# A change to a kernel

A Trainium2 kernel in Tile. Each change is traced through the code before it is run; then its result is given, and at the end why.

## The inputs

The reference program's inputs, by name, type and shape:

~~~text
L0_attn_x: float32 [16, 256, 256]
L0_attn_nu_log: float32 [32]
L0_attn_theta_log: float32 [32]
L0_attn_B_re: float32 [32, 256]
L0_attn_B_im: float32 [32, 256]
L0_attn_C_re: float32 [256, 32]
L0_attn_C_im: float32 [256, 32]
L0_attn_D: float32 [256]
L0_ffn_proj1: float32 [1024, 256]
L0_ffn_proj1_bias: float32 [1024]
L0_ffn_proj2: float32 [256, 1024]
L0_ffn_proj2_bias: float32 [256]
L0_ffn_gate_w: float32 [256, 8]
L1_attn_Wq: float32 [256, 3072]
L1_attn_Wkv_a: float32 [256, 128]
L1_attn_kv_norm_w: float32 [64]
L1_attn_Wkv_b: float32 [64, 4096]
L1_attn_Wo: float32 [2048, 256]
L1_ffn_base_w: float32 [256, 256]
L1_ffn_base_b: float32 [256]
L1_ffn_router_w: float32 [8, 256]
L1_ffn_router_b: float32 [8]
L1_ffn_lora_A: float32 [8, 256, 16]
L1_ffn_lora_B: float32 [8, 16, 256]
~~~

## The kernel

This version passes the check below. Parts that the changes do not touch are left out, as marked.

~~~python
import math
from contextlib import ExitStack
import numpy as np
import concourse.bass as bass
import concourse.tile as tile
from concourse import mybir
from concourse.masks import make_causal_mask, make_identity
from concourse._compat import with_exitstack
F32 = mybir.dt.float32
I32 = mybir.dt.int32
AF = mybir.ActivationFunctionType
ALU = mybir.AluOpType
AX = mybir.AxisListType
PSUM = bass.MemoryType.PSUM
P = 128
B, S, D = 16, 256, 256
NTOK = B * S
CH = 512
NCH = NTOK // CH
TPC = CH // P
NST = 32
FF = 1024
NFC = FF // P
NH = 16
NPAIR = NH // 2
NOPE, ROPE, VD, KVL = 128, 64, 128, 64
HR = ROPE // 2
NE, LR = 8, 16
LN_EPS = 1e-5
RMS_EPS = 1.1920928955078125e-07
LORA_SCALE = 32.0 / 16.0
BIG = 1e30
NWARM = 8
MAGIC = 12582912.0
@with_exitstack
def tile_two_layers(ctx: ExitStack, tc: tile.TileContext, d: dict, out: bass.AP):
    nc = tc.nc
    class InOrder:
        def __init__(self, engine):
            self.engine, self.last = engine, None
        def __getattr__(self, name):
            def call(*args, **kw):
                r = getattr(self.engine, name)(*args, **kw)
                if self.last is not None:
                    tc.add_manual_dep(
                        r.ins, self.last.name,
                        mybir.DependencyInfo(
                            mybir.DependencyClass.NoSync, mybir.DependencyReason.DATA
                        ),
                        reason="order",
                    )
                self.last = r.ins
                return r
            return call
    class Later:
        def __init__(self):
            self.todo, self.done, self.marks = [], 0, {}
        def mark(self, name):
            self.marks[name] = self.done + len(self.todo)
        def on(self, engine):
            later = self
            class Engine:
                def __getattr__(self, name):
                    return lambda *args, **kw: later.todo.append(
                        lambda: getattr(engine, name)(*args, **kw)
                    )
            return Engine()
        def write(self, n=None):
            if isinstance(n, str):
                n = self.marks[n] - self.done
            n = len(self.todo) if n is None else n
            for f in self.todo[:n]:
                f()
            del self.todo[:n]
            self.done += n
    pe = InOrder(nc.tensor)
    const = ctx.enter_context(tc.tile_pool(name="const", bufs=1))
    xpool = ctx.enter_context(tc.tile_pool(name="xres", bufs=1))
    w1 = ctx.enter_context(tc.tile_pool(name="w1", bufs=1))
    x_dram = d["x"].rearrange("b s d -> (b s) d")
    out_dram = out.rearrange("b s d -> (b s) d")
    X = []
    for ch in range(NCH):
        xt = xpool.tile([P, TPC, D], F32, tag=f"x{ch}", name=f"x{ch}")
        X.append(xt)
    def load_x(ch, e=nc.sync):
        e.dma_start(
            X[ch], x_dram[ch * CH : (ch + 1) * CH, :].rearrange("(j p) e -> p j e", p=P)
        )
    ident = const.tile([P, P], F32, tag="ident", name="ident")
    make_identity(nc, ident)
    mhalf = const.tile([P, TPC], F32, tag="mhalf", name="mhalf")
    nc.gpsimd.memset(mhalf, -0.5)
    phalf = const.tile([P, 1], F32, tag="phalf", name="phalf")
    nc.gpsimd.memset(phalf, 0.5)
    halfpi = const.tile([P, 1], F32, tag="halfpi", name="halfpi")
    nc.gpsimd.memset(halfpi, math.pi / 2)
    rot_q = const.tile([P, 2, S], F32, tag="rot_q", name="rot_q")
    kmask = const.tile([P, 32], F32, tag="kmask", name="kmask")
    rope_k = const.tile([P, 3, TPC, HR], F32, tag="rope_k", name="rope_k")
    desc = const.tile([P, TPC, NE], F32, tag="desc", name="desc")
    wlat = w1.tile([P, 2, NH, KVL], F32, tag="wlat", name="wlat")
    wrope = w1.tile([P, 2, NH // 4, 2, 4, HR], F32, tag="wrope", name="wrope")
    wkva = w1.tile([P, 2, P], F32, tag="wkva", name="wkva")
    wout = w1.tile([P, NPAIR, D], F32, tag="wout", name="wout")
    wmid = w1.tile([P, 2, P + NE], F32, tag="wmid", name="wmid")
    wbase = w1.tile([P, 2, D], F32, tag="wbase", name="wbase")
    wlb = w1.tile([P, D], F32, tag="wlb", name="wlb")
    bb_bc = w1.tile([P, D], F32, tag="bb_bc", name="bb_bc")
    rb_bc = w1.tile([P, NE], F32, tag="rb_bc", name="rb_bc")
    kvw_bc = w1.tile([P, KVL], F32, tag="kvw_bc", name="kvw_bc")
    def spread_rope(wraw, g):
        for c in range(2):
            for r in range(2):
                g.tensor_copy(
                    wrope[:, c, :, r, :, :],
                    wraw[c][:, :, HR * r : HR * r + HR].rearrange("p (g h) f -> p g h f", h=4),
                )
# ... lines 119 to 134 left out
    def layer_norm(pool, src, dst, tag, v=nc.vector, g=nc.gpsimd, between=None):
        st = pool.tile([P, TPC, 6], F32, tag="ln_st", name=f"st_{tag}")
        mv = pool.tile([P, TPC, 2], F32, tag="ln_mv", name=f"mv_{tag}")
        ve = pool.tile([P, TPC], F32, tag="ln_ve", name=f"ve_{tag}")
        rs = pool.tile([P, TPC], F32, tag="ln_rs", name=f"rs_{tag}")
# ... lines 140 to 152 left out
    def transpose_rows(psum, ptag, src, dst, tag, a=nc.scalar, v=nc.vector):
        for c in range(2):
            ps = psum.tile([P, CH], F32, tag=ptag, name=f"tp_{tag}_{c}")
            for j in range(TPC):
                pe.transpose(
                    ps[:, j * P : (j + 1) * P], src[:, j, c * P : (c + 1) * P], ident
                )
            if c == 0:
                a.copy(dst[:, c, :], ps)
            else:
                v.tensor_copy(dst[:, c, :], ps)
    def bc(ap, n):
        return ap.unsqueeze(1).to_broadcast([ap.shape[0], n, ap.shape[1]])
    def bc_in(ap, n):
        return ap.unsqueeze(2).to_broadcast([ap.shape[0], ap.shape[1], n])
    sm1 = ctx.enter_context(tc.tile_pool(name="sm1", bufs=2))
    x1 = ctx.enter_context(tc.tile_pool(name="x1", bufs=2))
    ak = ctx.enter_context(tc.tile_pool(name="ak1", bufs=2))
    qm = ctx.enter_context(tc.tile_pool(name="qm1", bufs=2))
    qr = ctx.enter_context(tc.tile_pool(name="qr1", bufs=1))
    qp = ctx.enter_context(tc.tile_pool(name="q1", bufs=2))
# ... lines 174 to 178 left out
    def m1(name, shape):
        return place["pool"].tile(shape, F32, tag=place["tag"], name=name)
# ... lines 181 to 185 left out
    def norm_begin(ch, ve=ve, gp=gp):
        k = chunks[ch]
        st = sm1.tile([P, TPC, 6], F32, tag="ln_st", name=f"st_1_{ch}")
        k.mv = sm1.tile([P, TPC, 2], F32, tag="ln_mv", name=f"mv_1_{ch}")
        v = sm1.tile([P, TPC], F32, tag="ln_ve", name=f"ve_1_{ch}")
        k.rs = sm1.tile([P, TPC], F32, tag="ln_rs", name=f"rs_1_{ch}")
        for j in range(TPC):
            ve.bn_stats(st[:, j, :], X[ch][:, j, :])
        for j in range(TPC):
            ve.bn_aggr(k.mv[:, j, :], st[:, j, :])
        ve.tensor_scalar(v, k.mv[:, :, 1], LN_EPS, None, ALU.add)
        gp.tensor_tensor(k.rs, v, mhalf, ALU.pow)
    def norm_end(ch):
        k = chunks[ch]
        k.xn = x1.tile([P, TPC, D], F32, tag="xn", name=f"xn1_{ch}", bufs=1)
        for j in range(TPC):
            ve.tensor_scalar(
                k.xn[:, j, :], X[ch][:, j, :], k.mv[:, j, 0:1], k.rs[:, j : j + 1],
                ALU.subtract, ALU.mult,
            )
    def transpose_chunk(ch):
        k = chunks[ch]
        k.xnT = x1.tile([P, 2, CH], F32, tag="xnT", name=f"xnT1_{ch}")
        for c in range(2):
            ps = m1(f"tp_1_{ch}_{c}", [P, CH])
            for j in range(TPC):
                pe.transpose(ps[:, j * P : (j + 1) * P], k.xn[:, j, c * P : (c + 1) * P], ident)
            ac.copy(k.xnT[:, c, :], ps)
    def kv_begin(ch):
# ... lines 215 to 222 left out
        k.row = ak.tile([P, TPC, P], F32, tag="row", name=f"row_{ch}")
        k.tmp = tmp = ak.tile([P, 3, TPC, KVL], F32, tag="tmp", name=f"tmp_{ch}", bufs=1)
        sq, ra, rb = tmp[:, 0], tmp[:, 1], tmp[:, 2]
        ss = sm1.tile([P, TPC], F32, tag="ss", name=f"ss_{ch}")
        k.rk = sm1.tile([P, TPC], F32, tag="rk", name=f"rk_{ch}")
# ... lines 228 to 238 left out
    def kv_end(ch):
        k = chunks[ch]
        sq = k.tmp[:, 0]
        ve.tensor_tensor(sq, k.pkv[:, :, 0:KVL], bc_in(k.rk, KVL), ALU.mult)
        ve.tensor_tensor(k.row[:, :, 0:KVL], sq, bc(kvw_bc, TPC), ALU.mult)
    def key_chunk(ch):
        k = chunks[ch]
        pk = m1(f"pk_{ch}", [P, CH])
        for j in range(TPC):
            pe.transpose(pk[:, j * P : (j + 1) * P], k.row[:, j, :], ident)
        k.kT = ak.tile([P, CH], F32, tag="kT", name=f"kT_{ch}")
        ac.copy(k.kT, pk)
    def router_chunk(ch):
        k = chunks[ch]
        lg = sm1.tile([P, TPC, NE], F32, tag="lg", name=f"lg_{ch}")
        mid = ak.tile([P, TPC, P], F32, tag="tmp", name=f"mid_{ch}", bufs=1)
# ... lines 255 to 267 left out
        def t3(name):
            return sm1.tile([P, TPC, NE], F32, tag=name, name=f"{name}_{ch}")
        def t2(name):
            return sm1.tile([P, TPC], F32, tag=name, name=f"{name}_{ch}")
        def first_max(l, n, between=None):
            m, fm, eq, oh = t2(f"m{n}"), t2(f"fm{n}"), t3(f"eq{n}"), t3(f"oh{n}")
            ve.tensor_reduce(m, l, AX.X, ALU.max)
            if between:
                between(m)
            ve.tensor_tensor(eq, l, bc_in(m, NE), ALU.is_equal)
            ve.tensor_tensor(eq, eq, desc, ALU.mult)
            ve.tensor_reduce(fm, eq, AX.X, ALU.max)
            ve.tensor_tensor(oh, desc, bc_in(fm, NE), ALU.is_equal)
            return m, oh
        ex = t3("ex")
        def exps(m):
            ve.tensor_tensor(ex, lg, bc_in(m, NE), ALU.subtract)
            ac.activation(ex, ex, AF.Exp)
# ... lines 286 to 300 left out
    G = 4
    NG = NH // G
    NQ = S // 32
    SCALE = 1.0 / math.sqrt(NOPE + ROPE)
# ... lines 305 to 307 left out
    def query_mm(n, t):
        q = groups[n]
        ch, g = divmod(n, NG)
        k = chunks[ch]
        if t == 0:
            q.qg = qp.tile([P, CH // 32, G, 32], F32, tag="qg", name=f"qg_{n}")
            q.rot = qr.tile([P, 2, CH], F32, tag="qrot", name=f"qrot_{n}")
            q.mul, q.ps = [None, None], [None] * 4
        q.ps[t] = ps = m1(f"pq_{n}_{t}", [P, CH])
        for c in range(2):
            if t < 2:
                w = wrope[:, c, g, t, :, :].rearrange("p h f -> p (h f)")
            else:
                h0 = g * G + 2 * (t - 2)
                w = wlat[:, c, h0 : h0 + 2, :]
            pe.matmul(ps, w, k.xnT[:, c, :], start=(c == 0), stop=(c == 1))
    def query_mul(n, t):
        q = groups[n]
        q.mul[t] = m = qm.tile([P, 2, CH], F32, tag="qmul", name=f"qmul_{n}_{t}")
        for r in range(2):
            ve.tensor_tensor(
                m[:, r, :].rearrange("p (b s) -> p b s", b=2),
                q.ps[t].rearrange("p (b s) -> p b s", b=2),
                bc(rot_q[:, r, :], 2), ALU.mult,
            )
    def query_lat(n, t):
        q = groups[n]
        for hh in range(2):
            ac.mul(
                q.qg[0:64, :, 2 * (t - 2) + hh, :],
                q.ps[t][64 * hh : 64 * hh + 64, :].rearrange("p (a q) -> p a q", q=32), SCALE,
            )
    def query_rot(n):
        q = groups[n]
        m0, m1_ = q.mul
        gp.tensor_tensor(q.rot[:, 0, :], m0[:, 0, :], m1_[:, 1, :], ALU.subtract)
        gp.tensor_tensor(q.rot[:, 1, :], m1_[:, 0, :], m0[:, 1, :], ALU.add)
    def query_move(n):
        q = groups[n]
        for r in range(2):
            for h in range(G):
                sp.dma_start(
                    q.qg[64 + 32 * r : 96 + 32 * r, :, h, :],
                    q.rot[32 * h : 32 * h + 32, r, :].rearrange("p (a q) -> p a q", q=32),
                )
    with ExitStack() as l0:
        w0 = l0.enter_context(tc.tile_pool(name="w0", bufs=1))
        sm = l0.enter_context(tc.tile_pool(name="sm0", bufs=3))
        a2 = l0.enter_context(tc.tile_pool(name="a0", bufs=2))
        hpool = l0.enter_context(tc.tile_pool(name="h0", bufs=10))
        banks_r = l0.enter_context(tc.tile_pool(name="ps0r", bufs=1, space=PSUM))
        banks_f = l0.enter_context(tc.tile_pool(name="ps0f", bufs=1, space=PSUM))
        def bank_of(shape, tag, name):
            pool = banks_f if tag[0] == "f" else banks_r
            return pool.tile(shape, F32, tag=tag, name=name)
        class Ring:
            def __init__(self, *names):
                self.names, self.n = names, 0
            def tile(self, shape, dtype, tag, name):
                self.n += 1
                return bank_of(shape, self.names[(self.n - 1) % len(self.names)], name)
        FIRST = 3
# ... lines 370 to 372 left out
        wraw = [qm.tile([P, NH, ROPE], F32, tag="qmul", name=f"wraw{c}") for c in range(2)]
        p1T = w0.tile([P, 2, FF], F32, tag="p1T", name="p1T")
        p2T = w0.tile([P, NFC, D], F32, tag="p2T", name="p2T")
        b1 = w0.tile([P, NFC], F32, tag="b1", name="b1")
        b2_bc = w0.tile([P, D], F32, tag="b2_bc", name="b2_bc")
        d_bc = w0.tile([P, D], F32, tag="d_bc", name="d_bc")
        bst = w0.tile([P, D], F32, tag="bst", name="bst")
        cst = w0.tile([P, D], F32, tag="cst", name="cst")
        sgn = w0.tile([P, 3], F32, tag="sgn", name="sgn")
        par = w0.tile([P, 2], F32, tag="par", name="par")
# ... lines 383 to 386 left out
        def load_p1(e, f0, f1):
            e.dma_start(p1T[:, :, f0:f1], p1d[:, :, f0:f1])
# ... lines 389 to 403 left out
        for ch in range(2, NCH):
            load_x(ch)
        load_layer1(wraw)
        def norm0(ch, between=None):
            xn = a2.tile([P, TPC, D], F32, tag="xn", name=f"xn0_{ch}")
            layer_norm(sm, X[ch], xn, f"0_{ch}", v0, g0, between)
            return xn
        def turn0(ch, xn):
            xnT = a2.tile([P, 2, CH], F32, tag="xnT", name=f"xnT0_{ch}")
            if ch == 1:
                transpose_rows(ps_mm, "mm", xn, xnT, f"0_{ch}", a0, v0)
            else:
                transpose_rows(ps_mm, "mm", xn, xnT, f"0_{ch}")
            return xnT
# ... lines 418 to 421 left out
        def exp_of(x, n, tag):
            t = [w0.tile([P, n], F32, tag=f"e{tag}{i}", name=f"e{tag}{i}") for i in range(5)]
            ki = w0.tile([P, n], I32, tag=f"e{tag}k", name=f"e{tag}k")
# ... lines 425 to 442 left out
        def tiny(name, n=1):
            return w0.tile([P, n], F32, tag=name, name=name)
# ... lines 445 to 477 left out
        bT = w0.tile([P, 2, 2 * NST], F32, tag="bT", name="bT")
        bsc = w0.tile([P, D], F32, tag="bsc", name="bsc")
        pv.tensor_scalar(bsc[0 : 2 * NST, :], bst[0 : 2 * NST, :], gs[0 : 2 * NST], None, ALU.mult)
        later.mark("gain")
        rot = w0.tile([P, 8, 2], F32, tag="rot", name="rot")
        u = tiny("u")
        f = tiny("f")
        def unit(k):
            c, s = rot[:, k, 0:1], rot[:, k, 1:2]
            pv.tensor_tensor(u, c, c, ALU.mult)
            pv.scalar_tensor_tensor(f, s, s, u, ALU.mult, ALU.add)
            pv.tensor_scalar(f, f, -0.5, 1.5, ALU.mult, ALU.add)
            pv.tensor_scalar(rot[:, k, :], rot[:, k, :], f, None, ALU.mult)
# ... lines 491 to 500 left out
        ct = w0.tile([P, S], F32, tag="ct", name="ct")
        stb = w0.tile([P, S], F32, tag="stb", name="stb")
        dtmp = w0.tile([P, 2, S // 2], F32, tag="dtmp", name="dtmp")
# ... lines 504 to 516 left out
        sns = w0.tile([P, S], F32, tag="sns", name="sns")
        pv.tensor_scalar(sns, stb, sgn[:, 1:2], -1.0, ALU.mult, ALU.mult)
        decay = w0.tile([P, S], F32, tag="decay", name="decay")
# ... lines 520 to 522 left out
        def turn_b():
            psb = ps_mm.tile([P, 2, 2 * NST], F32, tag="mm", name="psb")
            for c in range(2):
                pe.transpose(
                    psb[:, c, :], bsc[0 : 2 * NST, c * P : (c + 1) * P], ident[0 : 2 * NST, 0 : 2 * NST]
                )
            a0.copy(bT, psb)
        csc = w0.tile([P, D], F32, tag="csc", name="csc")
        pv.tensor_scalar(csc, cst, sgn[:, 1:2], None, ALU.mult)
        HG = 4
        folds = {}
        def fold_load(g):
            hs = slice(g * HG, (g + 1) * HG)
            big = qp.tile([P, 2, HG, D], F32, tag="qg", name=f"wqn_wo{g}")
            small = qm.tile([P, 2, HG, KVL], F32, tag="qmul", name=f"wkb_wvb{g}")
            wqn, wo, wkb, wvb = big[:, 0], big[:, 1], small[:, 0], small[:, 1]
            nc.sync.dma_start(wqn, d["wq_nopeT"][hs].rearrange("h p e -> p h e"))
            nc.sync.dma_start(wkb, d["wkb_T"][:, hs, :])
            nc.sync.dma_start(wvb, d["wvb_T"][:, hs, :])
            nc.sync.dma_start(
                wo, d["Wo"][g * HG * P : (g + 1) * HG * P, :].rearrange("(h p) e -> p h e", p=P)
            )
            folds[g] = wqn, wo, wkb, wvb
        def fold_keys(g, ring, v):
            wqn, wo, wkb, wvb = folds[g]
            hs = slice(g * HG, (g + 1) * HG)
            psq = ring.tile([P, 2, HG // 2, 2, KVL], F32, tag="mm", name=f"psq{g}")
            for h in range(HG):
                for c in range(2):
                    pe.matmul(
                        psq[:, c, h // 2, h % 2, :], wqn[:, h, c * P : (c + 1) * P],
                        wkb[:, h, :], start=True, stop=True,
                    )
            v.tensor_copy(wlat[:, :, hs, :], psq.rearrange("p c a b f -> p c (a b) f"))
        def fold_values(g, ring, a):
            wqn, wo, wkb, wvb = folds[g]
            prs = slice(g * HG // 2, (g + 1) * HG // 2)
            pso = ring.tile([P, HG // 2, D], F32, tag="mm", name=f"pso{g}")
            for h in range(HG):
                pe.matmul(
                    pso[64 * (h % 2) : 64 * (h % 2) + 64, h // 2, :], wvb[:, h, :],
                    wo[:, h, :], start=True, stop=True,
                )
            a.copy(wout[:, prs, :], pso)
        def fold_heads(g):
            fold_load(g)
            fold_keys(g, ps_mm, nc.vector)
            fold_values(g, ps_mm, nc.scalar)
        def hidden(ch, xnT, hT, n=NFC):
            for fc in range(len(hT), len(hT) + n):
                ph = ps_mm.tile([P, CH], F32, tag="mm", name=f"ph_{ch}_{fc}")
                for c in range(2):
                    pe.matmul(
                        ph, p1T[:, c, fc * P : (fc + 1) * P], xnT[:, c, :],
                        start=(c == 0), stop=(c == 1),
                    )
                ht = hpool.tile([P, CH], F32, tag="hT", name=f"hT_{ch}_{fc}")
                a0.activation(ht, ph, AF.Gelu, bias=b1[:, fc : fc + 1])
                hT.append(ht)
            return hT
        def swapped(dst, src):
            for b in range(2):
                for r in range(2):
                    i, o = 64 * b + 32 * (1 - r), 64 * b + 32 * r
                    v0.tensor_tensor(
                        dst[o : o + 32, :], src[i : i + 32, :], sns[i : i + 32, :], ALU.mult
                    )
        def recur_mm(ch, xnT, ring):
            pb = ring.tile([P, S], F32, tag="mm", name=f"pb_{ch}")
            for c in range(2):
                for b in range(2):
                    pe.matmul(
                        pb[64 * b : 64 * b + 64, :], bT[:, c, :],
                        xnT[:, c, b * S : (b + 1) * S], start=(c == 0), stop=(c == 1),
                    )
            return pb
        def recur_in(ch, pb):
            v = a2.tile([P, S], F32, tag="v", name=f"v_{ch}")
            w = a2.tile([P, S], F32, tag="w", name=f"w_{ch}")
            v0.tensor_tensor(v, pb, ct, ALU.mult)
            swapped(w, pb)
            return v, w
        def recur_scan(ch, v, w, ve, ge):
            ge.tensor_tensor(v, v, w, ALU.add)
            g = a2.tile([P, S], F32, tag="g", name=f"g_{ch}")
            ve.tensor_tensor_scan(g, decay, v, 0.0, ALU.mult, ALU.add)
            return g
        def recur_out(ch, g, w, ve, ge):
            swapped(w, g)
            h = a2.tile([P, S], F32, tag="hs", name=f"hs_{ch}")
            ve.tensor_tensor(h, g, ct, ALU.mult)
            ge.tensor_tensor(h, h, w, ALU.subtract)
            return h
        def recur(ch, xnT):
            v, w = recur_in(ch, recur_mm(ch, xnT, ps_mm))
            g = recur_scan(ch, v, w, nc.vector, nc.gpsimd)
            return recur_out(ch, g, w, nc.vector, nc.gpsimd)
        def mix_mm(ch, jp, hT, e):
            pf = ps_f.tile([P, 2, D], F32, tag="pf", name=f"pf_{ch}_{jp}")
            for fc in range(NFC):
                for j2 in range(2):
                    cols = slice((2 * jp + j2) * P, (2 * jp + j2 + 1) * P)
                    e.matmul(
                        pf[:, j2, :], hT[fc][:, cols], p2T[:, fc, :],
                        start=(fc == 0 and j2 == 0), stop=(fc == NFC - 1),
                        skip_group_check=True,
                    )
            return pf
        def mix(ch, jp, hT, silu=True, v=nc.vector, a=nc.scalar):
            pf = mix_mm(ch, jp, hT, pe)
            zf = a2.tile([P, 2, D], F32, tag="zf", name=f"zf_{ch}_{jp}", bufs=3)
            v.tensor_tensor(zf, pf, bc(b2_bc, 2), ALU.add)
            if ch and silu:
                a.activation(zf, zf, AF.Silu)
            return zf
        def direct(ch, xn, g=nc.gpsimd):
            t = a2.tile([P, TPC, D], F32, tag="dx", name=f"dx_{ch}")
            dx = [t[:, 2 * b : 2 * b + 2, :] for b in range(2)]
            for b in range(2):
                g.tensor_tensor(dx[b], xn[:, 2 * b : 2 * b + 2, :], bc(d_bc, 2), ALU.mult)
            return dx if ch < FIRST or ch == NCH - 1 else t
        def outs(ch, h, dx, v=nc.vector, ring=ps_y):
            py = [
                ring.tile([P, 2, D], F32, tag="py", name=f"py_{ch}_{b}") for b in range(2)
# ... lines 647 to 656 left out
        def finish0(ch, jp, dx, zf, e=nc.gpsimd):
            js = slice(2 * jp, 2 * jp + 2)
            e.tensor_tensor(dx[jp], dx[jp], zf, ALU.mult)
            e.tensor_tensor(X[ch][:, js, :], X[ch][:, js, :], dx[jp], ALU.add)
        FH, DH = FF // 2, D // 2
# ... lines 662 to 665 left out
        def a1(r, c):
            return p1T[:, c, FH * r : FH * (r + 1)]
        def b2(k, n):
            return p2T[:, 4 * k : 4 * k + 4, DH * n : DH * (n + 1)]
        def fast_weights1():
            w12 = x1.tile([P, 2, FH], F32, tag="xnT", name="w12")
            w56 = x1.tile([P, 2, FH], F32, tag="xn", name="w56", bufs=1)
            fw.w = {1: w12[:, 0], 2: w12[:, 1], 5: w56[:, 0], 6: w56[:, 1]}
            fw.w[7] = ak.tile([P, FH], F32, tag="kT", name="w7")
# ... lines 675 to 681 left out
            x36 = ak.tile([P, 2, S], F32, tag="row", name="x36")
            x417 = ak.tile([P, 3, S], F32, tag="tmp", name="x417", bufs=1)
            fw.x = {3: x36[:, 0], 4: x417[:, 0], 1: x417[:, 1]}
            fw.x6 = [x36[:, 1], w0.tile([P, S], F32, tag="bst", name="x6")]
            fw.x7 = [x417[:, 2], w0.tile([P, S], F32, tag="bsc", name="x7")]
            misc = qr.tile([P, 2, CH], F32, tag="qrot", name="misc")
            fw.f = misc[:, 0, :].rearrange("p (i s) -> p i s", i=2)
            fw.db = misc[:, 1, 0:DH]
        def fast_weights2():
            t12 = x1.tile([P, 2, 4, DH], F32, tag="xnT", name="t12")
            fw.t = {1: t12[:, 0], 2: t12[:, 1]}
            fw.t[3] = ak.tile([P, 4, DH], F32, tag="row", name="t3")
            fw.t[4] = ak.tile([P, 4, DH], F32, tag="kT", name="t4")
            g = g0
            g.tensor_tensor(fw.t[1], b2(0, 1), b2(0, 0), ALU.subtract)
            g.tensor_tensor(fw.t[2], b2(1, 1), fw.t[1], ALU.subtract)
            g.tensor_tensor(fw.t[4], fw.t[2], b2(1, 0), ALU.subtract)
            g.tensor_tensor(fw.t[3], b2(1, 1), b2(0, 1), ALU.subtract)
            g.tensor_tensor(fw.db, b2_bc[:, DH:D], b2_bc[:, 0:DH], ALU.subtract)
        def fast_tokens(ch, xnT, which, ps=None):
            b = lambda c, t: xnT[:, c, S * t : S * (t + 1)]
            p = lambda c, t: b(c, t) if ps is None else ps[:, S * t : S * (t + 1)]
            x = {**fw.x, 6: fw.x6[ch % 2], 7: fw.x7[ch % 2]}
            how = {
                4: (p(1, 0), b(0, 0), ALU.subtract), 3: (b(0, 1), p(1, 1), ALU.subtract),
                1: (b(0, 0), p(1, 1), ALU.add), 6: (p(0, 0), b(0, 1), ALU.add),
                7: (p(1, 0), b(1, 1), ALU.add),
            }
            for m in which:
                v0.tensor_tensor(x[m], *how[m])
        steps = {}
        def hid(q, bank, m, first):
            for ii in range(2):
                fc = 2 * q.h + ii
                pe.matmul(
                    bank[:, ii, :], fw.w[m][:, fc * P : (fc + 1) * P], q.xs[m],
                    start=first and ii == 0, stop=m not in (3, 4), skip_group_check=True,
                )
        def hid_a(t, xnT):
# ... lines 721 to 728 left out
            c4 = hpool.tile([P, 2, S], F32, tag="hT", name=f"c4_{t}")
# ... lines 730 to 734 left out
        def gelu(q, k, a, src):
            for ii in range(2):
                fc = 4 * k + 2 * q.h + ii
                a0.activation(a[:, ii, :], src[:, ii, :], AF.Gelu, bias=b1[:, fc : fc + 1])
        def hid_c(t):
            q = steps[t]
            hid(q, q.r[0], 5, False)
            hid(q, q.r[1], 2, False)
            for n, key in ((0, (1, 0)), (1, (0, 1))):
                q.a[key] = a = hpool.tile([P, 2, S], F32, tag="hT", name=f"a{key[0]}{key[1]}_{t}")
                gelu(q, key[1], a, q.r[n])
        def hid_e(t):
            q = steps[t]
            hid(q, q.r[1], 6, False)
            hid(q, q.r[0], 7, False)
            q.a[1, 1] = hpool.tile([P, 2, S], F32, tag="hT", name=f"a11_{t}")
            for n, key in ((1, (1, 1)), (0, (0, 0))):
                v0.tensor_tensor(q.a[key], fw.f, q.r[n], ALU.subtract)
                gelu(q, key[1], q.a[key], q.a[key])
        def sums(t, part=3):
            q = steps[t]
            a = q.a
            if part & 2:
                q.s = {n: hpool.tile([P, 2, S], F32, tag="hT", name=f"s{n}_{t}") for n in (1, 2)}
                g0.tensor_tensor(q.s[1], a[1, 0], a[1, 1], ALU.add)
                g0.tensor_tensor(a[1, 0], a[0, 0], a[1, 0], ALU.subtract)
                q.s[3] = a[1, 0]
            if part & 1:
                g0.tensor_tensor(q.s[2], q.s[1], a[0, 0], ALU.subtract)
        def sum4(t):
            q = steps[t]
            g0.tensor_tensor(q.a[0, 1], q.a[0, 1], q.s[2], ALU.subtract)
            q.s[4] = q.a[0, 1]
        def out_bank(ch, n):
            return bank_of([P, 2, 2, DH], f"f{n}", f"f{n}_{ch}")
        def prod(q, bank, z, left, right, first=False):
            for ii in range(2):
                for j2 in range(2):
                    pe.matmul(
                        bank[:, z, j2, :], left[:, ii, j2 * P : (j2 + 1) * P],
                        right[:, 2 * q.h + ii, :],
                        start=first and q.h == 0 and ii == 0 and j2 == 0,
                        stop=q.h == 1 and ii == 1, skip_group_check=True,
                    )
        outs_of = {}
        def out_a(t):
            q = steps[t]
            if q.h == 0:
                outs_of[t // 2] = [out_bank(t // 2, n) for n in range(3)]
            f = outs_of[t // 2]
            prod(q, f[0], 0, q.a[0, 1], b2(1, 0), True)
            prod(q, f[0], 1, q.a[0, 0], b2(0, 0))
            prod(q, f[1], 0, q.a[1, 1], fw.t[4], True)
        def out_b(t):
            q, f = steps[t], outs_of[t // 2]
            prod(q, f[2], 0, q.s[1], fw.t[1], True)
            prod(q, f[2], 1, q.s[3], fw.t[3])
        def out_c(t):
            q, f = steps[t], outs_of[t // 2]
            if q.h == 0:
                f.append(out_bank(t // 2, 3))
            prod(q, f[3], 0, q.s[2], fw.t[2], True)
            prod(q, f[3], 1, q.s[4], b2(1, 1))
        class Out:
            pass
        def zf_early(ch):
            o, f = Out(), outs_of[ch]
            o.dx = [fw.dx[ch][:, 2 * b : 2 * b + 2, :] for b in range(2)]
            o.z = [
                a2.tile([P, 2, D], F32, tag="zf", name=f"zf_{ch}_{t}", bufs=3) for t in range(2)
            ]
            o.u = w0.tile([P, 2, DH], F32, tag="dtmp", name=f"u_{ch}")
            o.u3 = w0.tile([P, 2, DH], F32, tag="stb", name=f"u3_{ch}")
            o.p5 = w0.tile([P, 2, DH], F32, tag="cst", name=f"p5_{ch}")
# ... lines 809 to 812 left out
        def zf_mid(ch, o):
            f = outs_of[ch]
            v0.tensor_tensor(o.u, o.u, f[3][:, 0], ALU.add)
            v0.tensor_tensor(o.u3, o.u, f[2][:, 1], ALU.add)
            v0.tensor_tensor(o.z[1][:, :, 0:DH], o.u3, f[1][:, 0], ALU.subtract)
        def zf_late(ch, o, e):
            e.tensor_tensor(o.u, o.u, o.p5, ALU.add)
            e.tensor_tensor(o.z[1][:, :, DH:D], o.u3, o.p5, ALU.add)
        def zf_last(ch, o):
            f = outs_of[ch]
            v0.tensor_tensor(o.z[0][:, :, DH:D], o.u, f[3][:, 1], ALU.add)
        X_RING = Ring("x")
        XF_RING = Ring("x", "f3")
        class Norm:
            pass
        def norm_stats(ch):
            n = Norm()
            st = sm.tile([P, TPC, 6], F32, tag="ln_st", name=f"st_0_{ch}")
            mv = sm.tile([P, TPC, 2], F32, tag="ln_mv", name=f"mv_0_{ch}")
            ve = sm.tile([P, TPC], F32, tag="ln_ve", name=f"ve_0_{ch}")
            n.rs = sm.tile([P, TPC], F32, tag="ln_rs", name=f"rs_0_{ch}")
            n.nm = w0.tile([P, TPC], F32, tag="nm0", name=f"nm_0_{ch}")
# ... lines 835 to 842 left out
        def norm_rows(ch, n):
            xn = a2.tile([P, TPC, D], F32, tag="xn", name=f"xn0_{ch}")
            for j in range(TPC):
                a0.activation(xn[:, j, :], X[ch][:, j, :], AF.Identity, bias=n.nm[:, j : j + 1])
                a0.activation(xn[:, j, :], xn[:, j, :], AF.Copy, scale=n.rs[:, j : j + 1])
            return xn
        def middle(ch, xn, xnT, norm2, fill, out1):
# ... lines 850 to 855 left out
            xn2 = norm_rows(ch + 1, norm2)
            out_a(t - 1) if prev else fill.write(8)
            v, w = recur_in(ch, recur_mm(ch, xnT, X_RING))
            hid_c(t)
            out_b(t - 1) if prev else fill.write(4)
            g = recur_scan(ch, v, w, v0, g0)
            if prev:
# ... lines 863 to 865 left out
            xnT2 = a2.tile([P, 2, CH], F32, tag="xnT", name=f"xnT0_{ch + 1}")
            def turn_half(c):
                ps = X_RING.tile([P, CH], F32, tag="mm", name=f"tp_0_{ch + 1}_{c}")
                for j in range(TPC):
                    pe.transpose(
                        ps[:, j * P : (j + 1) * P], xn2[:, j, c * P : (c + 1) * P], ident
                    )
                a0.copy(xnT2[:, c, :], ps)
                return ps
# ... lines 875 to 882 left out
            else:
                fill.write()
                o = out1
                o.z.append(a2.tile([P, 2, D], F32, tag="zf", name=f"zf_{ch - 1}_1", bufs=3))
# ... lines 887 to 905 left out
            sum4(t - 1)
            norm3 = norm_stats(ch + 2) if more else None
            outs(ch, h, [dx[:, 2 * b : 2 * b + 2, :] for b in range(2)], v0, XF_RING)
            finish0(ch - 1, 0, o.dx, o.z[0], g0)
# ... lines 910 to 912 left out
        def start():
            xn = a2.tile([P, TPC, D], F32, tag="xn", name="xn0_0")
            xnT = a2.tile([P, 2, CH], F32, tag="xnT", name="xnT0_0")
            st = sm.tile([P, TPC, 6], F32, tag="ln_st", name="st_0_0")
            mv = sm.tile([P, TPC, 2], F32, tag="ln_mv", name="mv_0_0")
            ve = sm.tile([P, TPC], F32, tag="ln_ve", name="ve_0_0")
            rs = sm.tile([P, TPC], F32, tag="ln_rs", name="rs_0_0")
            hT = [hpool.tile([P, CH], F32, tag="hT", name=f"hT_0_{fc}") for fc in range(NFC)]
            X0 = X[0]
            def warm():
                ps = ps_mm.tile([P, CH], F32, tag="mm", name="warm")
                for z in range(NWARM):
                    pe.matmul(ps[:, 0:P], ident, ident, start=True, stop=True)
            def stats(js):
                for j in js:
                    v0.bn_stats(st[:, j, :], X0[:, j, :])
                    v0.bn_aggr(mv[:, j, :], st[:, j, :])
                if js[-1] % 2:
                    z = slice(js[-1] - 1, js[-1] + 1)
                    v0.tensor_scalar(ve[:, z], mv[:, z, 1], LN_EPS, None, ALU.add)
                    g0.tensor_tensor(rs[:, z], ve[:, z], mhalf[:, z], ALU.pow)
            def apply(js):
                for j in js:
                    v0.tensor_scalar(
                        xn[:, j, :], X0[:, j, :], mv[:, j, 0:1], rs[:, j : j + 1],
                        ALU.subtract, ALU.mult,
                    )
            def turn(js):
                ps = ps_mm.tile([P, 2, 2 * P], F32, tag="mm", name=f"tp_0_0_{js[0]}")
                for c in range(2):
                    for j2, j in enumerate(js):
                        pe.transpose(
                            ps[:, c, j2 * P : (j2 + 1) * P], xn[:, j, c * P : (c + 1) * P], ident
                        )
                return ps
            def keep(js, ps):
                v0.tensor_copy(xnT[:, :, js[0] * P : (js[1] + 1) * P], ps)
            def hide(js, f0, f1):
                z = slice(js[0] * P, (js[1] + 1) * P)
                for fc in range(f0, f1):
                    ph = ps_mm.tile([P, 2 * P], F32, tag="mm", name=f"ph_0_{fc}_{js[0]}")
                    for c in range(2):
                        pe.matmul(
                            ph, p1T[:, c, fc * P : (fc + 1) * P], xnT[:, c, z],
                            start=(c == 0), stop=(c == 1),
                        )
                    a0.activation(hT[fc][:, z], ph, AF.Gelu, bias=b1[:, fc : fc + 1])
# ... lines 960 to 1019 left out
        for ch in range(FIRST, NCH - 1):
            xn, xnT, norm2, o = middle(ch, xn, xnT, norm2, fill, o)
        ch = NCH - 1
# ... lines 1023 to 1049 left out
        g = a2.tile([P, S], F32, tag="g", name=f"g_{ch}")
# ... lines 1051 to 1062 left out
        query_rot(0)
        query_move(0)
        for jp in range(2):
            finish0(ch - 1, jp, z6.dx, z6.z[jp], v0)
# ... lines 1067 to 1074 left out
        query_mul(1, 0)
        query_mm(1, 1)
        query_mul(1, 1)
        finish0(ch, 1, dx, zf, g0)
        query_rot(1)
        query_mm(1, 2)
        query_lat(1, 2)
    place.update(
        pool=ctx.enter_context(tc.tile_pool(name="ps_m1", bufs=5, space=PSUM)), tag="m1"
    )
    ps_sc = ctx.enter_context(tc.tile_pool(name="ps_sc", bufs=3, space=PSUM))
    a2 = ctx.enter_context(tc.tile_pool(name="a1", bufs=2))
    pp = ctx.enter_context(tc.tile_pool(name="p1", bufs=2))
    fix = ctx.enter_context(tc.tile_pool(name="fix1", bufs=1))
    dp = ctx.enter_context(tc.tile_pool(name="far1", bufs=3, space=bass.MemoryType.DRAM))
    def mid_chunk(ch):
        k = chunks[ch]
        pmT = m1(f"pmT_{ch}", [P, CH])
        for j in range(TPC):
            pe.transpose(pmT[:, j * P : (j + 1) * P], k.mg[:, j, :], ident)
        k.mT = a2.tile([P, CH], F32, tag="mT", name=f"mT_{ch}", bufs=1)
        ac.copy(k.mT, pmT)
    def gate_begin(ch, jp):
        k = chunks[ch]
        if jp == 0:
            k.g2 = a2.tile([P, TPC, D], F32, tag="g2", name=f"g2_{ch}")
        pg = m1(f"pg_{ch}_{jp}", [P, 2, D])
        for j2 in range(2):
            cols = slice((2 * jp + j2) * P, (2 * jp + j2 + 1) * P)
            for c in range(2):
                pe.matmul(
                    pg[:, j2, :], k.xnT[:, c, cols], wbase[:, c, :],
                    start=(c == 0), stop=False,
                )
            pe.matmul(pg[:, j2, :], k.mT[:, cols], wlb, start=False, stop=True)
        k.h = a2.tile([P, 2, D], F32, tag="h", name=f"h_{ch}_{jp}", bufs=1)
        ve.scalar_tensor_tensor(k.h, pg, 0.5, bc(bb_bc, 2), ALU.mult, ALU.add)
        ac.activation(k.g2[:, 2 * jp : 2 * jp + 2, :], k.h, AF.Tanh)
    def gate_end(ch, jp):
        k = chunks[ch]
        g = k.g2[:, 2 * jp : 2 * jp + 2, :]
        ve.scalar_tensor_tensor(g, g, 1.0, k.h, ALU.add, ALU.mult)
    PACK = (((7, 0), (6, 256)), ((5, 0), (4, 192), (3, 384)), ((2, 0), (1, 96), (0, 192)))
    WID = [P if a < 4 else S for a in range(NQ)]
    OFF = [sum(WID[:a]) for a in range(NQ)]
    nc.gpsimd.memset(kmask, 0.0)
    for h in range(G):
        nc.gpsimd.affine_select(
            out=kmask[32 * h : 32 * h + 32, :], in_=kmask[32 * h : 32 * h + 32, :],
            compare_op=ALU.is_ge, fill=-BIG, base=0, pattern=[[-1, 32]], channel_multiplier=1,
        )
    NPR = 2
    prs = [fix.tile([P, sum(WID)], F32, tag=f"pr{n}", name=f"pr{n}") for n in range(NPR)]
    for t in prs:
        for a in range(NQ):
            w = 32 * (a + 1)
            if w < WID[a]:
                gp.memset(t[:, OFF[a] + w : OFF[a] + WID[a]], 0.0)
    class Unit:
        def __init__(self, i):
            self.i = i
            self.ch, r = divmod(i, 2 * NG)
            self.g, self.b = divmod(r, 2)
            self.n = f"{self.ch}_{self.g}_{self.b}"
            self.pr = prs[i % NPR]
    def score_pack(u, pi):
        k, b, pack = chunks[u.ch], u.b, PACK[pi]
        if pi == 0:
            u.nm = sm1.tile([P, NQ], F32, tag="nm", name=f"nm_{u.n}", bufs=3)
            u.sr = sm1.tile([P, NQ], F32, tag="sr", name=f"sr_{u.n}", bufs=3)
        qg = groups[u.i // 2].qg
        sc = ps_sc.tile([P, CH], F32, tag="sc", name=f"sc_{u.n}_{pi}")
        for a, o in pack:
            pe.matmul(
                sc[:, o : o + 32 * (a + 1)], qg[:, b * NQ + a, :, :].rearrange("p h q -> p (h q)"),
                k.kT[:, b * S : b * S + 32 * (a + 1)], start=True, stop=True,
            )
        ends = [o + 32 * (a + 1) for a, o in pack]
        step = ends[1] - ends[0]
        n = len(pack)
        assert ends == [ends[0] + step * z for z in range(n)]
        if ends[0] - 32 + step * n <= CH:
            diag = sc[:, ends[0] - 32 : ends[0] - 32 + step * n].rearrange("p (n s) -> p n s", n=n)[:, :, 0:32]
        else:
            diag = sc[:, ends[0] - step : ends[-1]].rearrange("p (n s) -> p n s", n=n)[:, :, step - 32 : step]
        ve.tensor_tensor(diag, diag, bc(kmask, n), ALU.add)
        for a, o in pack:
            ve.tensor_reduce(
                u.nm[:, a : a + 1], sc[:, o : o + 32 * (a + 1)], AX.X, ALU.max, negate=True
            )
        for a, o in pack:
            w = 32 * (a + 1)
            ac.activation(
                u.pr[:, OFF[a] : OFF[a] + w], sc[:, o : o + w], AF.Exp,
                bias=u.nm[:, a : a + 1], accum_out=u.sr[:, a : a + 1],
            )
    def normalise(u, packs):
        blocks = [a for pi in packs for a, _ in PACK[pi]]
        lo, hi = min(blocks), max(blocks) + 1
        ve.reciprocal(u.sr[:, lo:hi], u.sr[:, lo:hi])
        for a in blocks:
            v = u.pr[:, OFF[a] : OFF[a] + 32 * (a + 1)]
            gp.tensor_scalar(v, v, u.sr[:, a : a + 1], 1.0, ALU.mult, ALU.mult)
    THIRDS = ((0, 0), (4, 0), (4, 4))
    def turn(u, z):
        if z == 1:
            u.turned = pp.tile([P, 4, 3, P], F32, tag="turned", name=f"turned_{u.n}", bufs=2)
        a0, k0 = THIRDS[z]
        o, w = OFF[a0], WID[a0]
        ve.transpose(
            u.turned[:, :, z, :].rearrange("p k (a q) -> p a k q", q=32),
            u.pr[:, o : o + 4 * w].rearrange("p (a k s) -> p a k s", a=4, s=32)[
                :, :, k0 : k0 + 4, :
            ],
        )
    def send(u):
        u.far = dp.tile([4, 32, G, 3, P], F32, tag="far", name=f"far_{u.n}", bufs=3)
        for h in range(G):
            sp.dma_start(
                u.far[:, :, h, :, :].rearrange("k s z q -> s k z q"),
                u.turned[32 * h : 32 * h + 32, :, :, :],
            )
    def new_pT(u):
        u.pT = pp.tile([P, G, 3, P], F32, tag="pT", name=f"pT_{u.n}", bufs=4)
    def fetch(u):
        new_pT(u)
        sp.dma_start(u.pT, u.far.rearrange("k s h z q -> (k s) h z q"))
    def turn_here(u, z):
        if z == 1:
            new_pT(u)
        a0, k0 = THIRDS[z]
        pt = m1(f"pt_{u.n}_{z}", [P, CH])
        for y in range(4):
            o = OFF[a0] + y * WID[a0] + 32 * k0
            pe.transpose(pt[:, y * P : (y + 1) * P], u.pr[:, o : o + P], ident)
        for y, e in ((0, ac.copy), (2, ve.tensor_copy)):
            e(
                u.pT[:, :, z, 32 * y : 32 * y + 64].rearrange("p h (a q) -> p a h q", q=32),
                pt[:, y * P : (y + 2) * P].rearrange("p (a h q) -> p a h q", a=2, h=G),
            )
    def values(u, e=None):
        k, b = chunks[u.ch], u.b
        av = m1(f"av_{u.n}", [P, 2, S])
        for p2 in range(2):
            for kb in range(2):
                for hh in range(2):
                    h = 2 * p2 + hh
                    pe.matmul(
                        av[64 * hh : 64 * hh + 64, p2, P * kb : S].rearrange(
                            "p (z s) -> p z s", s=P
                        ),
                        k.row[:, 2 * b + kb, 0:KVL],
                        u.pT[:, h, 2:3, :] if kb else u.pT[:, h, 0:2, :],
                        start=(kb == 0), stop=(kb == 1),
                    )
        if b == 0:
            k.attT.append(a2.tile([P, 2, CH], F32, tag="attT", name=f"attT_{u.n}", bufs=6))
        (e or ac.copy)(k.attT[u.g][:, :, b * S : (b + 1) * S], av)
    def finish_mm(ch, j, p0, p1):
        k = chunks[ch]
        if p0 == 0:
            if ch == NCH - 1 and j < 3:
                k.po[j] = ps_sc.tile([P, CH], F32, tag="sc", name=f"po_{ch}_{j}")
            else:
                k.po[j] = m1(f"po_{ch}_{j}", [P, CH])
        for p in range(p0, p1):
            pe.matmul(
                k.po[j][:, 0:D], k.attT[p // 2][:, p % 2, j * P : (j + 1) * P], wout[:, p, :],
                start=(p == 0), stop=(p == NPAIR - 1),
            )
    def finish_out(ch, j, last=False):
        k = chunks[ch]
        tag, bufs = (("o", 2), ("o", 2), ("h", 1), ("tmp", 1))[j if last else 0]
        o = a2.tile([P, D], F32, tag=tag, name=f"o_{ch}_{j}", bufs=bufs)
        ve.tensor_tensor(o, k.po[j][:, 0:D], k.g2[:, j, :], ALU.mult)
        (ve if last else gp).tensor_tensor(o, o, X[ch][:, j, :], ALU.add)
        t0 = ch * CH + j * P
        (sp if last else gp).dma_start(out_dram[t0 : t0 + P, :], o)
    PER = 2 * NG
    LAST = NCH * PER
    FINISH = (3, 4, 5, 7)
    units = [Unit(i) for i in range(LAST)]
    for i in range(LAST):
        ch, r = divmod(i, PER)
        odd = i % 2 == 1
        u, w = units[i], units[i - 1] if i else None
        here = w is not None and w.i >= LAST - 2
        n = (i + 3) // 2 if odd else (i + 2) // 2
        n = n if n < len(groups) else None
        more = ch + 1 < NCH
        last = ch - 1 if ch and r in FINISH else None
        if 2 <= i:
            fetch(units[i - 2])
        score_pack(u, 0)
        if w:
            normalise(w, (2,))
        if r == 1:
            gate_end(ch, 0)
        if r == 2:
            gate_end(ch, 1)
            if more and ch:
                norm_end(ch + 1)
        if r == 5 and more:
            kv_end(ch + 1)
        if w:
            for z in (1, 2):
                turn_here(w, z) if here else turn(w, z)
        if r == 0:
            mid_chunk(ch)
        if r == 7 and more:
            key_chunk(ch + 1)
        if n is not None:
            query_mm(n, 0 if odd else 3)
            if not odd:
                query_lat(n, 3)
        score_pack(u, 1)
        if odd and n is not None:
            query_mm(n, 1)
            query_mul(n, 0)
        if w:
            if here:
                turn_here(w, 0)
            else:
                turn(w, 0)
                send(w)
        if not odd:
            if n is not None:
                query_move(n)
            if i >= 4:
                values(units[i - 4])
                values(units[i - 3])
        score_pack(u, 2)
        normalise(u, (0, 1))
        if odd and n is not None:
            query_mm(n, 2)
            query_mul(n, 1)
            query_rot(n)
            query_lat(n, 2)
        if r < 2:
            gate_begin(ch, r)
        if r == 0 and more and ch:
            norm_begin(ch + 1)
        if r == 2 and more:
            transpose_chunk(ch + 1)
        if r == 4 and more:
            kv_begin(ch + 1)
        if r == 6 and more:
            router_chunk(ch + 1)
        if last is not None:
            j = FINISH.index(r)
            finish_mm(last, j, 0, NPAIR)
            finish_out(last, j)
    ch = NCH - 1
    u0, u1 = units[LAST - 2], units[LAST - 1]
    normalise(u1, (2,))
    turn_here(u1, 1)
    turn_here(u1, 2)
    values(units[LAST - 4])
    values(units[LAST - 3], ve.tensor_copy)
    values(u0)
    turn_here(u1, 0)
    for j in range(TPC):
        finish_mm(ch, j, 0, 6)
    values(u1, ve.tensor_copy)
    for j in range(TPC):
        finish_mm(ch, j, 6, NPAIR)
        finish_out(ch, j, last=True)
def _layout(v):
    def deint(w):
        return w[..., 0::2], w[..., 1::2]
    cat = np.concatenate
    a = {"x": v["L0_attn_x"]}
    a["par"] = np.stack([np.tile(v["L0_attn_nu_log"], 4), np.tile(v["L0_attn_theta_log"], 4)], 1)
    br, bi = v["L0_attn_B_re"], v["L0_attn_B_im"]
    a["B_stack"] = cat([br, bi, bi, br], 0)
    cr, ci = v["L0_attn_C_re"].T, v["L0_attn_C_im"].T
    a["C_stack"] = np.stack([cat([cr, ci, cr, ci], 0), cat([ci, cr, ci, cr], 0)], 0)
    a["D"] = v["L0_attn_D"]
    a["proj1T"] = v["L0_ffn_proj1"].T
    a["proj1_b"] = v["L0_ffn_proj1_bias"].reshape(NFC, P).T
    a["proj2T"] = v["L0_ffn_proj2"].T
    a["proj2_b"] = v["L0_ffn_proj2_bias"]
    wq = v["L1_attn_Wq"].reshape(D, NH, NOPE + ROPE)
    a["wq_nopeT"] = wq[:, :, :NOPE].transpose(1, 2, 0)
    r1, r2 = deint(wq[:, :, NOPE:])
    a["wq_rope"] = cat([r1, r2], 2)
    sw = cat([r2, r1], 2)
    a["wq_swap"] = cat([sw[:, 1::2], sw[:, 0::2]], 2)
    wa = v["L1_attn_Wkv_a"]
    a["wkv_a"] = cat([wa[:, :KVL], *deint(wa[:, KVL:])], 1)
    a["kv_norm_w"] = v["L1_attn_kv_norm_w"]
    wb = v["L1_attn_Wkv_b"].reshape(KVL, NH, NOPE + VD)
    a["wkb_T"] = wb[:, :, :NOPE].transpose(2, 1, 0)
    a["wvb_T"] = wb[:, :, NOPE:].transpose(2, 1, 0)
    a["Wo"] = v["L1_attn_Wo"]
    a["base_wT"] = v["L1_ffn_base_w"].T
    a["base_b"] = v["L1_ffn_base_b"]
    a["w_mid"] = cat([v["L1_ffn_lora_A"].transpose(1, 0, 2).reshape(D, NE * LR), v["L1_ffn_router_w"].T], 1)
    a["router_b"] = v["L1_ffn_router_b"]
    a["lora_B"] = v["L1_ffn_lora_B"].reshape(NE * LR, D)
    f4 = np.float32
    sg = np.ones((P, 3), f4)
    sg[96:128, 0] = -1.0
    sg[32:64, 1] = sg[96:128, 1] = -1.0
    sg[:, 2] = -1.0
    a["signs"] = sg
    freqs = (1.0 / f4(10000.0) ** (np.arange(0, ROPE, 2, dtype=f4) / f4(ROPE))).astype(f4)
    ang = np.arange(S, dtype=f4)[:, None] * freqs[None, :]
    cos, sin = np.cos(ang).astype(f4), np.sin(ang).astype(f4)
    scale = f4(1.0 / math.sqrt(NOPE + ROPE))
    one = np.ones((KVL, S), f4)
    cc, ss = cat([cos.T, cos.T], 0), cat([-sin.T, sin.T], 0)
    a["rope_q"] = np.stack([cat([one, cc], 0), cat([cc, one], 0), cat([ss, ss], 0)], 1) * scale
    rk = np.stack([cos, -sin, sin], 0).reshape(3, S // P, P, HR)
    a["rope_k"] = np.tile(rk, (1, TPC * P // S, 1, 1)).transpose(2, 0, 1, 3)
    a["desc"] = np.broadcast_to(np.arange(NE, 0, -1, dtype=f4), (P, TPC, NE))
    return {n: np.ascontiguousarray(z) for n, z in a.items()}
def kernel(**inputs):
    import concourse.bacc as _bacc
    from concourse.bass_utils import run_bass_kernel_spmd as _run
    nc = _bacc.Bacc("TRN2", target_bir_lowering=False, num_devices=1)
    laid = _layout({n: np.asarray(z) for n, z in inputs.items()})
    arrays, args = {}, {}
    for name, a in laid.items():
        arrays[f"in_{name}_dram"] = a
        args[name] = nc.dram_tensor(
            f"in_{name}_dram", a.shape, mybir.dt.from_np(a.dtype), kind="ExternalInput"
        ).ap()
    out = nc.dram_tensor("out_0_dram", (B, S, D), F32, kind="ExternalOutput").ap()
    with tile.TileContext(nc) as tc:
        tile_two_layers(tc, args, out)
    r = _run(nc, [arrays], core_ids=[0])
    return r.results[0]["out_0_dram"]
~~~

## The check

Each version is built for the chip and then run in the instruction-level simulator with its race detector on. The run must end, and the outputs must be finite and agree with the reference within bounds. A version can fail by a data race, a semaphore race, a deadlock, NaN or inf, wrong values, a read of memory that it has not written, or a refusal by the build. The simulator fills memory that was never written with NaN and refuses most reads of bytes that still belong to an earlier tile. Tile gives a tile its slot at its first write; tiles of one tag take their slots in the order in which the code first writes them, while other ready work may be reordered; a deadlock over slots is found when the kernel is built. The race detector takes semaphore waits and drains, with what follows from them, as order. Queue order serves between TensorE's matmuls and transposes, except in the row-tile case below; on another engine it does not order a compute instruction's write after an earlier compute instruction's read, whatever the distance. It also counts as data races, when nothing orders them, two engines on one PSUM bank and 32-partition quadrant, reads included; two matmuls from different row tiles of one tiling mode into one bank and quadrant; and two Pool instructions in which different Q7 cores both read or both write the same 16 partitions, the cores being counted from each operand's start partition. A wait on an engine's compute instruction covers its earlier compute instructions. Most reads of SBUF or PSUM bytes last written under another tensor's name are refused, padding included.

## Change 1, to the kernel above

~~~diff
--- before.py
+++ after.py
@@ -1276,6 +1276,10 @@
                 norm_end(ch + 1)
         if r == 5 and more:
             kv_end(ch + 1)
+        if i == LAST - 1:
+            finish_mm(last, 3, 0, NPAIR)
+            finish_out(last, 3)
+            last = None
         if w:
             for z in (1, 2):
                 turn_here(w, z) if here else turn(w, z)
@@ -1291,6 +1295,8 @@
         if odd and n is not None:
             query_mm(n, 1)
             query_mul(n, 0)
+        if i == 2:
+            query_move(n)
         if w:
             if here:
                 turn_here(w, 0)
@@ -1298,7 +1304,7 @@
                 turn(w, 0)
                 send(w)
         if not odd:
-            if n is not None:
+            if n is not None and i > 2:
                 query_move(n)
             if i >= 4:
                 values(units[i - 4])
@@ -1327,14 +1333,16 @@
     ch = NCH - 1
     u0, u1 = units[LAST - 2], units[LAST - 1]
     normalise(u1, (2,))
+    finish_mm(ch, 0, 0, 4)
+    values(units[LAST - 4])
+    finish_mm(ch, 1, 0, 4)
     turn_here(u1, 1)
     turn_here(u1, 2)
-    values(units[LAST - 4])
     values(units[LAST - 3], ve.tensor_copy)
     values(u0)
     turn_here(u1, 0)
     for j in range(TPC):
-        finish_mm(ch, j, 0, 6)
+        finish_mm(ch, j, 4 if j < 2 else 0, 6)
     values(u1, ve.tensor_copy)
     for j in range(TPC):
         finish_mm(ch, j, 6, NPAIR)
~~~

### Trace

1. The diff, hunk by hunk.
 - Hunk 1: for `i == LAST - 1`, `finish_mm(last, 3, 0, NPAIR)` and `finish_out(last, 3)` move up, before the turns. This touches the `m1` PSUM tag, the `o` tag and an output DMA.
 - Hunk 2: `if i == 2: query_move(n)` is added before `turn(w, 0)` and `send(w)`. It touches sp DMAs from `qrot` to `qg`.
 - Hunk 3: the later call is now guarded by `n is not None and i > 2`.
 - Hunk 4: in the tail, `finish_mm(ch, 0, 0, 4)` and `finish_mm(ch, 1, 0, 4)` run early around `values(units[LAST - 4])`. The later loop starts at `4 if j < 2 else 0`. This touches the `sc` PSUM tag and `attT`.

2. Hunk 1. `LAST` = 8·8 = 64, so i = 63, ch = 7, r = 7. `FINISH = (3, 4, 5, 7)` contains 7, so `last` = 6 and `FINISH.index(7)` = 3, which matches the literal 3. Are all four `attT` tiles of chunk 6 ready? Its units are 48 to 55. `values(units[i - 4])` and `values(units[i - 3])` at i = 58 cover 54 and 55, five trips earlier. In `m1`, `po_6_3` now comes before `pt_62_1`, and its reader `finish_out` is written directly after it, so the slot is freed without needing a later tile. `last = None` stops a second call. Closed.

3. Hunk 2, i = 2. n = (2+2)//2 = 2. Are the sources of `query_move(2)` ready? At i = 1, n = (1+3)//2 = 2, and that trip writes `query_mm(n, 0)`, `query_mul(n, 0)`, `query_mm(n, 1)`, `query_mm(n, 2)`, `query_mul(n, 1)`, `query_rot(n)` and `query_lat(n, 2)`. So `qrot_2` is complete in program order, and Tile makes the DMA wait for it. `qg_2` takes the slot of `qg_0`, whose last reader is `score_pack(u, 2)` of unit 1, written before `query_lat(2, 2)`. The DMAs now precede `send(units[1])` on sp, but `fetch(units[1])` comes only at i = 3. No cycle arises here.

4. Hunk 3: which even trips does `i > 2` drop? Both i = 2, replaced by hunk 2, and i = 0. At i = 0, n = (0+2)//2 = 1 and `groups` reaches at least that far, since `query_mm(1, 2)` ran in layer 0. The old code therefore called `query_move(1)` at i = 0. The new code calls it neither at `if i == 2` (n = 2 there) nor at i = 4 (n = 3).

5. Could `query_move(1)` be made elsewhere? The layer 0 tail shows `query_move(0)`, then `query_mul(1, 0)`, `query_mm(1, 1)`, `query_mul(1, 1)`, `query_rot(1)`, `query_mm(1, 2)`, `query_lat(1, 2)`, and the block ends. The left-out lines 1067 to 1074 precede `query_mul(1, 1)` and `query_rot(1)`, which write the data to be moved. No printed line after `query_rot(1)` moves group 1.

6. What then fills `qg_1`? `query_lat(1, 2)` and `query_lat(1, 3)` write only `q.qg[0:64, ...]`. Partitions 64 to 127 come only from `q.qg[64 + 32 * r : 96 + 32 * r, :, h, :]` in `query_move`. Their reader at i = 2 is `score_pack(units[2], 0)`, with `groups[2 // 2].qg` = `qg_1`. Its matmul takes `qg[:, b * NQ + a, :, :]`, all 128 partitions, so half the operand was never written under that tensor.

7. What do those bytes hold? Pool `q1`, tag `qg`, bufs 2, is also used by `wqn_wo{g}` of shape [P, 2, 4, 256] = 2048 floats per partition, the size of `qg` at 16·4·32 = 2048. Whichever fold tiles were loaded left bytes under another name; a slot never loaded holds bytes never written. Either way the read is refused, not merely numerically wrong. Tile waits only on writers that exist, and none exists for these rows, so no build cycle follows. `qrot_1` merely loses a reader, and its single slot passes to `qrot_2` after its writes.

8. Hunk 4. `finish_mm(7, 0, 0, 4)` reads `attT[0]` and `attT[1]`, units 56 to 59; the last two were done at i = 62. `po_7_0` and `po_7_1` take `sc` tiles, distinct banks, so their open groups do not share `has_written` bits; the Trainium skill's PSUM page says a first matmul clears the whole bank on the quadrants written. The resumed calls, p = 4 and 5, read `attT[2]`, completed by `values(units[LAST - 3], ...)`. With p0 = 4 no new tile is taken, and `po_7_2` is the third `sc` slot. Closed.

9. Weighing. Hunks 1, 2 and 4 hold up. The guard in hunk 3 also removes the move for group 1 at i = 0, on every schedule. The first symptom expected is unit 2's score matmul reading partitions 64 to 127 of `qg_1`, bytes that still belong to an earlier tile or were never written. The forecast is a refused read.

Verdict before the run: it reads memory that it has not written, or goes out of bounds (chance of passing: 2 in 100).

### Result

The version read memory that it had not written, or went out of bounds.

~~~text
RuntimeError: Attempt to read data for sbuf tensor qg_1_2228 (id: 328) accessed memory that's potentially conflicting with
  - wqn_wo3_893 (line 536, id: 146)
~~~

## Trying a fix

Steps 4 to 7 already find this. The message names `qg_1` as the tensor read and `wqn_wo3` as the earlier tile whose bytes remain. The guard `i > 2` drops `query_move(1)` at i = 0; the repair excludes only i = 2, which the new call serves.

~~~diff
--- before.py
+++ after.py
@@ -1305,5 +1305,5 @@
                 send(w)
         if not odd:
-            if n is not None and i > 2:
+            if n is not None and i != 2:
                 query_move(n)
             if i >= 4:
~~~

With `i != 2`, group 1 is moved at i = 0 where the passing kernel moved it, group 2 at the new early place, and later groups as before, so each is moved once. No tile is added. The remaining risk is a fault hidden behind the refused read: the early move on sp, or the `sc` and `m1` order in the last trip and tail. Their writers and releases all come earlier in the code, so this weighs little. Chance of passing: 93 in 100.

The patched version passed the check.

The run confirms that the refused read is gone and shows no second fault; the patched version was not run on a chip. The patch cures the fault by making the missing move again. It keeps the early move for group 2 and gives up no part of the change. A `query_move(1)` after the printed `query_rot(1)` is another place, untried. No run tested hunk 1, the early move or hunk 4 alone.

## Why change 1 failed

The deciding rule comes from the check: most reads of bytes last written under another tensor's name are refused, and Tile can order a reader only after writers that the code contains. By the code a chip would be harmed too: the rotary rows would hold fold weights, and the scores of units 2 and 3 would be wrong (not run). In the passing kernel the guard `n is not None` alone kept the call at i = 0.

The trace in hindsight. Steps 4 to 6 decided it. One detail of the trace is false and changes no conclusion: the tile that step 2 calls `pt_62_1` is named `pt_7_3_0_1` by the code. The message settles the doubt left open in step 7: the slot had been loaded by a fold. The patched version keeps hunks 1, 2 and 4, and its pass agrees with steps 2, 3 and 8.

To carry over. When a call is moved to another place in the loop body for one trip, list every trip on which the old guard held, the first included, and check that the new guards together still cover each exactly once; here `i > 2` excluded i = 0 as well as i = 2.
